# A change to a kernel

A Trainium2 kernel in raw Bass. Each change is traced through the code before it is run; then its result is given, and at the end why.

## The inputs

From the reference program:

~~~python
kernel_name = 'mk_lm_tower_d1_tok_ids1024_r4_69df43'
~~~

The reference program's inputs, by name, type and shape:

~~~text
x: int32 [32, 512]
L0_tok_W: float32 [256, 50257]
L0_attn_Win_f: float32 [1024, 256]
L0_attn_convw_f: float32 [512, 4]
L0_attn_convb_f: float32 [512]
L0_attn_Wx_f: float32 [80, 512]
L0_attn_Wdt_f: float32 [512, 16]
L0_attn_bdt_f: float32 [512]
L0_attn_Alog_f: float32 [512, 32]
L0_attn_Dp_f: float32 [512]
L0_attn_Wout_f: float32 [256, 512]
L0_attn_ln_g_f: float32 [256]
L0_attn_ln_b_f: float32 [256]
L0_attn_Win_b: float32 [1024, 256]
L0_attn_convw_b: float32 [512, 4]
L0_attn_convb_b: float32 [512]
L0_attn_Wx_b: float32 [80, 512]
L0_attn_Wdt_b: float32 [512, 16]
L0_attn_bdt_b: float32 [512]
L0_attn_Alog_b: float32 [512, 32]
L0_attn_Dp_b: float32 [512]
L0_attn_Wout_b: float32 [256, 512]
L0_attn_ln_g_b: float32 [256]
L0_attn_ln_b_b: float32 [256]
L0_attn_Wfuse: float32 [256, 512]
L0_attn_bfuse: float32 [256]
L0_ffn_ln1_weight: float32 [256]
L0_ffn_ln1_bias: float32 [256]
L0_ffn_ln2_weight: float32 [256]
L0_ffn_ln2_bias: float32 [256]
L0_ffn_qkv_weight: float32 [384, 256]
L0_ffn_proj_weight: float32 [256, 256]
L0_ffn_router_weight: float32 [256, 8]
L0_ffn_moe_w1: float32 [8, 256, 512]
L0_ffn_moe_w2: float32 [8, 512, 256]
~~~

## The kernel

This version passes the check below. Parts that the changes do not touch are left out, as marked.

~~~python
import numpy as np
from collections import namedtuple
from contextlib import ExitStack
import concourse.bass as bass
from concourse import mybir
F32 = mybir.dt.float32
F32R = mybir.dt.float32r
BF16 = mybir.dt.bfloat16
I32 = mybir.dt.int32
U32 = mybir.dt.uint32
ALU = mybir.AluOpType
ACT = mybir.ActivationFunctionType
# ... lines 13 to 15 left out
KD = DM // P
DI = 512
MD = DI // P
NP = MD // 2
# ... lines 20 to 25 left out
SEQ = 512
NSEQ = 32
# ... lines 28 to 30 left out
DIRS = 2
# ... lines 32 to 35 left out
def mamba_stage(nc, tok_ids, table, w, h1_dram):
    ctx = ExitStack()
    with ctx:
        def sb(name, shape, dt=F32):
            return ctx.enter_context(nc.sbuf_tensor(name, shape, dt))
        def sem(name):
            return ctx.enter_context(nc.semaphore(name))
# ... lines 43 to 51 left out
        dp = [sb(f"dp{d}", [P, MD]) for d in range(DIRS)]
# ... lines 53 to 66 left out
        ids = sb("ids", [P, (NSEQ + 2) * TT], I32)
# ... lines 68 to 78 left out
        uc = [sb(f"uc{d}", [P, MD, SEQ]) for d in range(DIRS)]
# ... lines 80 to 86 left out
        wk = sb("wk", [P, MD, SEQ])
        yz = sb("yz", [P, MD, SEQ])
        qq = sb("qq", [P, MD, SEQ])
# ... lines 90 to 98 left out
        dall = sb("dall", [P, 1])
# ... lines 100 to 103 left out
        pss = ctx.enter_context(nc.psum_tensor("pss", [P, SEQ], F32))
        po = [ctx.enter_context(nc.psum_tensor(f"po{i}", [P, SEQ], F32)) for i in range(KD)]
        bc_dram = [nc.dram_tensor(f"bc{d}", [2 * NS, SEQ], F32).ap() for d in range(DIRS)]
# ... lines 107 to 113 stand in the diff
        def wait_apart(eng, semaphore, value):
            value = value if isinstance(value, int) else eng.to_reg(value)
            eng.wait_ge(S["c_tab"], 1)
            eng.wait_ge(semaphore, value)
# ... lines 118 to 123 left out
        def weights(eng, d):
# ... lines 125 to 134 left out
            for dst, name in ((convb, "convb"), (bdt, "bdt"), (dp, "Dp"), (lng, "ln_g")):
# ... lines 136 to 142 left out
        def _(sp):
            sp.dma_start(ids[:], tok_ids).then_inc(S["ld_ids"], 16)
            weights(sp, 0)
            def broadcast(t, d):
                if not (isinstance(t, int) and t < 2):
                    wait_apart(sp, S["hc_ok"], t - 1)
# ... lines 149 to 156 left out
            def more_states(t, d):
                wait_apart(sp, S["fl_ok"], 3 * t + 3)
                go = sp.value_load(live[0:1, d:d + 1], min_val=0, max_val=1)
                with sp.If(go > 0):
                    with sp.Fori(1, NS) as n:
                        c = sp.snap(sp_count)
                        if not (isinstance(t, int) and t == 0):
                            sp.wait_ge(S["hc_ok"], t)
# ... lines 165 to 184 left out
            with sp.Fori(1, NSEQ - 1) as s:
                slots(s)
            last = NSEQ - 1
# ... lines 188 to 190 left out
            sp.wait_ge(S["h1_st"], 16 * NSEQ)
            sp.wait_ge(S["bcast"], 16 * (2 * NSEQ + 1))
        @block.gpsimd
        def _(pool):
            pool.memset(ones[:], 1.0).then_inc(S["c_tab"], 1)
            pool.wait_ge(S["c_tab"], 1)
            pool.memset(eps[:], EPS).then_inc(S["c_tab"], 1)
            pool.wait_ge(S["c_tab"], 2)
            pool.memset(neg_half[:], -0.5).then_inc(S["c_tab"], 1)
            pool.wait_ge(S["c_tab"], 3)
            pool.memset(ident[:], 0.0).then_inc(S["c_tab"], 1)
            pool.wait_ge(S["c_tab"], 4)
            pool.affine_select(out=ident[:], in_=ident[:], compare_op=ALU.not_equal, fill=1.0, base=0,
                               pattern=[[-1, P]], channel_multiplier=1).then_inc(S["c_tab"], 1)
            pool.wait_ge(S["c_tab"], 5)
            pool.affine_select(out=smask0[:], in_=ones[0:NS, :], compare_op=ALU.is_gt, fill=0.0, base=0,
                               pattern=[[0, P]], channel_multiplier=1).then_inc(S["c_tab"], 1)
            pool.wait_ge(S["c_tab"], 6)
            pool.wait_ge(S["ld_ids"], 16)
            def gather(s):
                if not (isinstance(s, int) and s == 0):
                    pool.wait_ge(S["gath"], 16 * TT * s)
                    pool.wait_ge(S["xn_ok"], TT * s)
                    pool.wait_ge(S["h0_ok"], s)
                pool.tensor_copy(idc[:], ids[:, bass.ds(s * TT, TT)]).then_inc(S["idc_ok"], 1)
                wait_apart(pool, S["idc_ok"], s + 1)
                for j in range(TT):
                    pool.indirect_dma_start(out=g[:, j, :], out_offset=None, in_=table,
                                            in_offset=bass.IndirectOffsetOnAxis(ap=idc[:, j:j + 1].bitcast(U32), axis=0)
                                            ).then_inc(S["gath"], 16)
            def ln_scale(s):
                wait_apart(pool, S["st_ok"], s + 1)
                if not (isinstance(s, int) and s == 0):
                    wait_apart(pool, S["xn_ok"], TT * s)
                pool.tensor_scalar(r4[:], mv[:, :, 1], 1.0, EPS, ALU.mult, ALU.add).then_inc(S["lnv_ok"], 1)
                pool.tensor_scalar(nmean[:], mv[:, :, 0], -1.0, 0.0, ALU.mult, ALU.add).then_inc(S["lnv_ok"], 1)
                pool.wait_ge(S["lnv_ok"], 2 * s + 2)
                pool.tensor_tensor(rstd[:], r4[:], neg_half[:], ALU.pow).then_inc(S["lnr_ok"], 1)
                pool.wait_ge(S["lnr_ok"], 2 * s + 1)
                pool.tensor_tensor(shift[:], nmean[:], rstd[:], ALU.mult).then_inc(S["lnr_ok"], 1)
# ... lines 231 to 235 left out
            def keep_residual(s):
                if not (isinstance(s, int) and s < 2):
                    pool.wait_ge(S["h1_st"], 16 * (s - 1))
                pool.wait_ge(S["prep_v"], 3 * DIRS + 2)
                pool.wait_ge(S["gath"], 16 * TT * (s + 1))
                pool.tensor_tensor(h0c[:, bass.ds(s % 2, 1)].squeeze(1), g[:],
                                   cvec[:].unsqueeze(1).to_broadcast([P, TT, DM]), ALU.add).then_inc(S["h0_ok"], 1)
            def add_rows(t, d, s):
                wait_apart(pool, S["fin_ok"], TT * (t + 1))
                wait_apart(pool, S["h1_st"], 16 * (s + 1))
                if not (isinstance(t, int) and t == 0):
                    wait_apart(pool, S["acc"], 16 * t)
# ... lines 248 to 284 stand in the diff
            add_rows(2 * NSEQ - 2, 0, NSEQ - 1)
            row_scale(2 * NSEQ - 1)
            add_rows(2 * NSEQ - 1, 1, NSEQ - 1)
            pool.wait_ge(S["acc"], 16 * DIRS * NSEQ)
            pool.wait_ge(S["gath"], 16 * TT * (NSEQ + 2))
        @block.scalar
        def _(act):
            weights(act, 1)
            def scan_weights():
# ... lines 294 to 299 left out
                for d in range(DIRS):
                    act.activation(amat[d][:], amat[d][:], ACT.Copy, scale=-1.0).then_inc(S["prep_a"], 1)
                act.wait_ge(S["prep_a"], 3 * DIRS)
            def row_var(t):
# ... lines 304 to 306 left out
                act.activation(r2[:], pss[:, 0:TT], ACT.Identity, bias=eps[:], scale=1.0 / DM).then_inc(S["rv_ok"], 1)
            def ln_apply(s):
# ... lines 309 to 311 left out
                for j in range(TT):
                    act.activation(xn[:, j, :], g[:, j, :], ACT.Identity, bias=shift[:, j:j + 1],
                                   scale=rstd[:, j:j + 1]).then_inc(S["xn_ok"], 1)
            def xt_copy(s):
                for k in range(KD):
                    act.wait_ge(S["xt_ps"], KD * s + k + 1)
                    act.activation(xt[0][:, k, :], pj[k][:], ACT.Copy).then_inc(S["xt_ok"], 1)
            def last_tap_and_bias(t, d, tiles):
                tap = TAPS - 1
# ... lines 321 to 327 stand in the diff
            def z_silu(t, d, tiles):
                for m in tiles:
                    act.wait_ge(S["z_ps"], MD * t + m + 1)
                    if not (isinstance(t, int) and t < 2):
                        act.wait_ge(S["yz_ok"], NP * (t - 2) + m // 2 + 1)
                    act.activation(zs[d][:, m, :], pj[m][:], ACT.Silu).then_inc(S["z_ok"], 1)
            def uc_silu(t, d, tiles):
                for m in tiles:
                    act.wait_ge(S["cv"], PAD * MD * t + last_tap(m))
                    act.activation(uc[d][:, m, :], uc[d][:, m, :], ACT.Silu).then_inc(S["uc_ok"], 1)
            def xd_copy(t, d):
                act.wait_ge(S["xd_ps"], t + 1)
                if not (isinstance(t, int) and t < 2):
                    act.wait_ge(S["xd_st"], 16 * (t - 1))
                act.activation(xd[d][0:NXR, :], px[0:NXR, :], ACT.Copy).then_inc(S["xd_ok"], 1)
            def v_copy(t, d, tiles):
# ... lines 344 to 350 stand in the diff
                                   ).then_inc(S["v_ok"], 1)
            def softplus_abs(t, halves=range(NP)):
                for h in halves:
                    mm = slice(2 * h, 2 * h + 2)
                    act.wait_ge(S["v_ok"], MD * t + 2 * h + 2)
                    if not (isinstance(t, int) and t == 0):
                        act.wait_ge(S["g_ok"], NP * (t - 1) + h + 1)
                    act.activation(lg[:, mm, :], v[:, mm, :], ACT.Abs).then_inc(S["vc_ok"], 1)
            def softplus_exp(t, halves=range(NP)):
                for h in halves:
                    mm = slice(2 * h, 2 * h + 2)
                    act.wait_ge(S["vc_ok"], NP * t + h + 1)
                    if not (isinstance(t, int) and t == 0):
                        act.wait_ge(S["h_ok"], MD * (t - 1) + 2 * h + 2)
                    act.activation(y[:, mm, :], lg[:, mm, :], ACT.Exp, scale=-1.0).then_inc(S["y_ok"], 1)
            def softplus_sum(t, halves=range(NP)):
                for h in halves:
                    mm = slice(2 * h, 2 * h + 2)
# ... lines 369 to 374 stand in the diff
                    mm = slice(2 * h, 2 * h + 2)
                    act.wait_ge(S["w_ok"], NP * t + h + 1)
                    act.activation(lg[:, mm, :], wk[:, mm, :], ACT.Ln).then_inc(S["l_ok"], 1)
            def decays(t, d):
# ... lines 379 to 386 stand in the diff
                    act.activation(fo[:, k, :], po[k][:], ACT.Copy).then_inc(S["fo_ok"], 1)
                    act.activation(sq[:, k, :], po[k][:], ACT.Square).then_inc(S["sq_ok"], 1)
            def finish(t, d):
# ... lines 390 to 392 left out
                for j in range(TT):
                    act.wait_ge(S["f_ps"], 2 * t + j // 2 + 1)
                    act.activation(fb[d][:, j, :], po[j // 2][:, (j % 2) * DM:(j % 2 + 1) * DM], ACT.Copy,
                                   scale=r3[:, j:j + 1]).then_inc(S["fin_ok"], 1)
            def more_states(t, d):
                wait_apart(act, S["fl_ok"], 3 * t + 3)
                go = act.value_load(live[0:1, d:d + 1], min_val=0, max_val=1)
                with act.If(go > 0):
                    with act.Fori(1, NS) as n:
                        c = act.snap(act_count)
                        for m in range(MD):
                            act.wait_ge(S["e_h"], c * MD + m + 1)
                            act.wait_ge(S["h_ok"], MD * t + m + 1)
                            act.activation(y[:, m, :], v[:, m, :], ACT.Exp, scale=amat[d][:, m, bass.ds(n, 1)]
                                           ).then_inc(S["e_da"], 1)
                        act.reg_add(act_count, act_count, 1)
                    wait_apart(act, S["e_y"], act.snap(act_count) * MD + 1)
                with act.Else():
# ... lines 411 to 429 stand in the diff
            ln_apply(0)
            xt_copy(0)
# ... lines 432 to 438 stand in the diff
            softplus_abs(0)
# ... lines 440 to 450 stand in the diff
                    if d == 0:
                        xt_copy(s + 1)
                    softplus_exp(t + 1, (0,))
# ... lines 454 to 456 left out
                    if not (first and d == 0):
                        row_var(t - 1)
                    softplus_log(t + 1, (0,))
                    softplus_sum(t + 1, (1,))
# ... lines 461 to 470 stand in the diff
        def _(pe):
            mm = nc.tensor.matmul
            pe.wait_ge(S["c_tab"], 5)
            def fused_bias():
# ... lines 475 to 480 left out
                mm(po[0][:, 0:DM], ones[0:1, :], bfus[:], start=False, stop=True).then_inc(S["ct_ok"], 1)
# ... lines 482 to 489 left out
            def in_proj(t, d, half, tiles):
                ps = ("u_ps", "z_ps")[half]
                for m in tiles:
                    if half == 1:
                        pe.wait_ge(S["a_ok"], MD * t + m + 1)
                        pe.wait_ge(S["cv"], PAD * MD * t + last_tap(m))
                    elif not (isinstance(t, int) and t == 0):
                        pe.wait_ge(S["v_ok"], MD * (t - 1) + m + 1)
                    c = half * DI + m * P
                    for k in range(KD):
                        for n, (wp, xp) in enumerate(PARTS):
# ... lines 501 to 513 stand in the diff
                    pe.wait_ge(S["z_ok"], MD * t + m + 1)
                    rows = slice(DT_ROWS[m % 2], DT_ROWS[m % 2] + RK)
                    mm(pj[m][:], wdt[d][rows, m * P:(m + 1) * P], xd[d][rows, :], start=True, stop=True
                       ).then_inc(S["dt_ps"], 1)
            def dead_sums(t, d):
                pe.wait_ge(S["xm_ok"], t + 1)
                for m in range(MD):
                    i = mm(px[:, m:m + 1], wdta[d][2 * NS:NX, m * P:(m + 1) * P], xmax[2 * NS:NX, :],
                           start=True, stop=True)
                i.then_inc(S["qd_ps"], 1)
            def dead_count(t):
                pe.wait_ge(S["gt_ok"], 2 * t + 2)
                mm(px[:, 8:8 + MD], ones[:], dgt[:], start=True, stop=True).then_inc(S["cnt_ps"], 1)
            def state_sum(t):
                pe.wait_ge(S["bc_ok"], t + 1)
                if not (isinstance(t, int) and t < 2):
                    pe.wait_ge(S["rv_ok"], t - 1)
# ... lines 531 to 538 stand in the diff
                        pe.wait_ge(S["yz_ok"], NP * t + m // 2 + 1)
                        i = mm(po[k][:], wout[d][:, m, k * P:(k + 1) * P], yz[:, m, :],
                               start=(m == 0), stop=(m == MD - 1))
                    i.then_inc(S["o_ps"], 1)
            def row_squares(t, last=False):
                pe.wait_ge(S["sq_ok"], KD * (t + 1))
                if not last:
                    pe.wait_ge(S["q_ok"], NP * (t + 2))
                for j in range(TT):
                    for k in range(KD):
# ... lines 549 to 558 stand in the diff
                            i = mm(po[h][:, jj * DM:(jj + 1) * DM], fo[:, k, j * P:(j + 1) * P], wfus[d][:, k, :],
                                   start=(k == 0), stop=(k == KD - 1))
# ... lines 561 to 586 stand in the diff
            in_proj(0, 0, 0, range(MD))
            fused_bias()
            front(0, 0, 0, False, 0)
            pe.wait_ge(S["prep_w"], 1)
            def slots(s, first):
                for d in range(DIRS):
                    t = 2 * s + d
                    front(t + 1, 1 - d, s + 1, d == 0, 1 if first and d == 0 else 2)
            slots(0, True)
            with pe.Fori(1, NSEQ) as s:
                slots(s, False)
            fusion(2 * NSEQ - 1, 1)
            row_squares(2 * NSEQ - 1, True)
        @block.vector
        def _(dve):
            tt, ts, stt = nc.vector.tensor_tensor, nc.vector.tensor_scalar, nc.vector.scalar_tensor_tensor
            dve.wait_ge(S["c_tab"], 6)
# ... lines 604 to 608 left out
            def bias_rows():
                weights_in(dve)
                for d in range(DIRS):
                    for k in range(KD):
                        c = d * KD + k
                        i = ts(fo[:, 0, c * P:(c + 1) * P], ones[:], lnb[d][:, k:k + 1], None, ALU.mult)
# ... lines 615 to 619 left out
            def out_weights():
                for d in range(DIRS):
                    nc.vector.tensor_reduce(wmean[:, d, :], wout[d][:], AX_X, ALU.add).then_inc(S["prep_v"], 1)
                dve.wait_ge(S["prep_v"], 3 * DIRS)
                ts(wmean[:], wmean[:], 1.0 / DM, None, ALU.mult).then_inc(S["prep_v"], 1)
                dve.wait_ge(S["prep_v"], 3 * DIRS + 1)
                dve.wait_ge(S["ct_ok"], 1)
                nc.vector.tensor_copy(cvec[:], po[0][:, 0:DM]).then_inc(S["prep_v"], 1)
                for d in range(DIRS):
                    for m in range(MD):
                        ts(wout[d][:, m, :], wout[d][:, m, :], wmean[:, d, m:m + 1], None, ALU.subtract)
                    for k in range(KD):
                        ts(wfus[d][:, k, :], wfus[d][:, k, :], lng[d][:, k:k + 1], None, ALU.mult)
                    tt(alb[d][:], almin[d][:], bdt[d][:], ALU.add)
# ... lines 634 to 636 left out
            def ln_stats(s):
                dve.wait_ge(S["gath"], 16 * TT * (s + 1))
                if not (isinstance(s, int) and s == 0):
                    dve.wait_ge(S["xn_ok"], TT * s)
                for j in range(TT):
                    i = nc.vector.bn_stats(stats[:, j, :], g[:, j, :])
                i.then_inc(S["gt2"], 1)
                wait_apart(dve, S["gt2"], s + 1)
                for j in range(TT):
                    i = nc.vector.bn_aggr(mv[:, j, :], stats[:, j, :])
                i.then_inc(S["st_ok"], 1)
# ... lines 648 to 651 left out
            def conv(t, d):
                for pair, n in ((0, 0), (0, 1), (0, 2), (1, 0), (1, 1), (1, 2)):
                    tap = TAPS - 2 - n
                    late, early = slice(n + 1, SEQ), slice(0, SEQ - n - 1)
                    to, of = (late, early) if d == 0 else (early, late)
                    for m in (2 * pair, 2 * pair + 1):
# ... lines 658 to 661 left out
                        stt(uc[d][:, m, to], pj[m][:, of], convw[d][:, m, tap:tap + 1], uc[d][:, m, to],
                            ALU.mult, ALU.add).then_inc(S["cv"], 1)
            def bc_product(t, d):
                dve.wait_ge(S["xd_ok"], t + 1)
                if not (isinstance(t, int) and t == 0):
                    dve.wait_ge(S["s_ps"], t)
                    dve.wait_ge(S["qd_ps"], t)
                tt(bcp[:], px[NS:2 * NS, :], xd[d][0:NS, :], ALU.mult).then_inc(S["bc_ok"], 1)
                nc.vector.tensor_reduce(xmax[2 * NS:NX, :], xd_rows(d), AX_X, ALU.max,
                                        apply_absolute_value=True).then_inc(S["xm_ok"], 1)
            def dead_test(t, d):
                dve.wait_ge(S["qd_ps"], t + 1)
                if not (isinstance(t, int) and t == 0):
                    dve.wait_ge(S["cnt_ps"], t)
                tt(dgt[:], alb[d][:], px[:, 0:MD], ALU.subtract).then_inc(S["gt_ok"], 1)
                dve.wait_ge(S["gt_ok"], 2 * t + 1)
                stt(dgt[:], dgt[:], DEAD_LOG, alok[d][:], ALU.is_gt, ALU.mult).then_inc(S["gt_ok"], 1)
            def dead_mask(t, d):
                dve.wait_ge(S["cnt_ps"], t + 1)
                nc.vector.tensor_reduce(dct[:], px[:, 8:8 + MD], AX_X, ALU.add).then_inc(S["fl_ok"], 1)
                dve.wait_ge(S["fl_ok"], 3 * t + 1)
                ts(dall[:], dct[:], DI - 0.5, None, ALU.is_gt).then_inc(S["fl_ok"], 1)
                ts(live[0:1, d:d + 1], dct[0:1, :], DI - 0.5, None, ALU.is_le).then_inc(S["fl_ok"], 1)
            def pairs():
                return [(h, slice(2 * h, 2 * h + 2)) for h in range(NP)]
            def over_pair(row):
                return row.unsqueeze(1).to_broadcast([P, 2, SEQ])
            def softplus(t):
                for h, mm in pairs():
                    dve.wait_ge(S["w_ok"], NP * t + h + 1)
                    dve.wait_ge(S["l_ok"], NP * t + h + 1)
                    stt(wk[:, mm, :], wk[:, mm, :], 1.0, lg[:, mm, :], ALU.subtract, ALU.subtract
                        ).then_inc(S["g_ok"], 1)
                    dve.wait_ge(S["g_ok"], NP * t + h + 1)
                    tt(wk[:, mm, :], y[:, mm, :], wk[:, mm, :], ALU.subtract).then_inc(S["d0_ok"], 1)
            def softplus_end(t):
                dve.wait_ge(S["d0_ok"], NP * (t + 1))
                stt(v[:], v[:], 0.0, wk[:], ALU.max, ALU.add).then_inc(S["dt_ok"], 1)
            def scan(t, d):
                step = slice(None) if d == 0 else slice(None, None, -1)
                for m in range(MD):
                    dve.wait_ge(S["da_ok"], MD * t + m + 1)
                    dve.wait_ge(S["tp_ok"], MD * t + m + 1)
                    nc.vector.tensor_tensor_scan(tp[:, m, step], y[:, m, step], tp[:, m, step], 0.0, ALU.mult, ALU.add
                                                 ).then_inc(S["h_ok"], 1)
            def dead_part(t, d):
# ... lines 708 to 719 stand in the diff
                   ).then_inc(S["hc_ok"], 1)
            def more_states(t, d):
                wait_apart(dve, S["fl_ok"], 3 * t + 3)
                go = dve.value_load(live[0:1, d:d + 1], min_val=0, max_val=1)
                step = slice(None) if d == 0 else slice(None, None, -1)
                with dve.If(go > 0):
                    with dve.Fori(1, NS) as n:
# ... lines 727 to 730 left out
                        for m in range(MD):
                            at = MD * c + m + 1
                            dve.wait_ge(S["e_y"], at)
                            tt(eh, wk[:, m, :], bb[1 - d][:, 0, :], ALU.mult).then_inc(S["e_tp"], 1)
                            dve.wait_ge(S["e_tp"], at)
                            dve.wait_ge(S["e_da"], at)
                            nc.vector.tensor_tensor_scan(sq[:, 0, step], y[:, m, step], sq[:, 0, step], 0.0, ALU.mult, ALU.add
                                                         ).then_inc(S["e_h"], 1)
# ... lines 739 to 745 stand in the diff
                with dve.Else():
                    dve.nop()
# ... lines 748 to 754 stand in the diff
                    dve.wait_ge(S["o_ps"], KD * t)
                dve.wait_ge(S["z_ok"], MD * (t + 1))
                for h, mm in pairs():
                    dve.wait_ge(S["yv_ok"], NP * t + h + 1)
                    tt(yz[:, mm, :], tp[:, mm, :], zs[d][:, mm, :], ALU.mult).then_inc(S["yz_ok"], 1)
# ... lines 760 to 762 left out
            dve.nop().then_inc(S["e_y"], 1)
            split_win(0)
            ln_stats(0)
# ... lines 766 to 771 stand in the diff
            dead_test(0, 0)
            dead_mask(0, 0)
            softplus(0)
            softplus_end(0)
            def slots(s):
# ... lines 777 to 784 stand in the diff
                    outputs(t, d)
                    more_states(t, d)
                    if d == 0:
# ... lines 788 to 793 stand in the diff
                    softplus_end(t + 1)
            slots(0)
            with dve.Fori(1, NSEQ) as s:
# ... lines 797 to 814 left out
X_ROWS = NSEQ * SEQ + PAIR
# ... lines 816 to 820 left out
NTILE = NSEQ * SEQ // P
FF = 512
MF = FF // P
CAP = -(-NSEQ * SEQ * TOP * 5 // (NE * 4))
HALF = 256
HT = HALF // P
MAX_PAIRS = NSEQ * SEQ // PAIR
# ... lines 828 to 830 left out
def attention_stage(nc, w, h1_dram, out, xd_dram, moe):
    ctx = ExitStack()
    with ctx:
        def sb(name, shape, dt=F32):
            return ctx.enter_context(nc.sbuf_tensor(name, shape, dt))
# ... lines 836 to 875 left out
        before = sb("a_before", [P, P], BF16)
# ... lines 877 to 881 left out
        first = sb("a_first", [P, TT])
# ... lines 883 to 913 left out
        S = {n: ctx.enter_context(nc.semaphore("a_" + n)) for n in names}
        block = ctx.enter_context(nc.Block())
        def wait_apart(eng, *waits):
            waits = [(s, v if isinstance(v, int) else eng.to_reg(v)) for s, v in waits]
            eng.wait_ge(S["c0"], 1)
            for semaphore, value in waits:
                if not (isinstance(value, int) and value <= 0):
                    eng.wait_ge(semaphore, value)
# ... lines 922 to 924 left out
        h1_v = h1_dram.rearrange("(s b) c -> b s c", s=NSEQ)
        out_v = out[0:NSEQ * SEQ, :].rearrange("(s b) c -> b s c", s=NSEQ)
        @block.sync
        def _(sp):
# ... lines 929 to 963 left out
            for c in range(NCH + 1):
# ... lines 965 to 967 left out
                if c == 3:
                    sp.wait_ge(S["tab"], TABLES_R)
                    sp.dma_start(out[NSEQ * SEQ:NSEQ * SEQ + PAIR, :].rearrange("(p j) c -> p j c", p=P),
# ... lines 971 to 979 left out
        def _(pool):
# ... lines 981 to 998 left out
            rows = slice(GD, GD + S_A)
# ... lines 1000 to 1029 left out
            def scales1(c):
                wait_apart(pool, (S["st1"], 2 * c + 2), (S["core_ok"], TT * c))
                pool.tensor_scalar(ve[:, 0, :], mv[:, :, 1], 1.0, EPS, ALU.mult, ALU.add).then_inc(S["rq1"], 1)
                pool.tensor_scalar(ve[:, 1, :], mv[:, :, 1], 1.0 + EPS, EPS * EPS, ALU.mult, ALU.add
# ... lines 1034 to 1038 left out
                pool.tensor_tensor(root[:], ve[:, 1, :], rs1[:, 1, :], ALU.mult).then_inc(S["root_ok"], 1)
                pool.wait_ge(S["root_ok"], c + 1)
                pool.tensor_tensor(step[:, c * TT:(c + 1) * TT], root[:], rs1[:, 0, :], ALU.mult
                                   ).then_inc(S["step_ok"], 1)
            def scales2(c):
                wait_apart(pool, (S["st2"], 2 * c + 2), (S["x2_ok"], TT * c))
                pool.tensor_scalar(ve2[:], mv2[:, :, 1], 1.0, EPS, ALU.mult, ALU.add).then_inc(S["ve2"], 1)
# ... lines 1046 to 1049 left out
            def normalise(c):
                for n, i in enumerate(BANKS):
                    pool.wait_ge(S["rc_ok"], 4 * c + n + 1)
                    pool.tensor_tensor(ss[:, 4 * i:4 * i + 4], ss[:, 4 * i:4 * i + 4], per_row(rs, i),
                                       ALU.mult).then_inc(S["p_ok"], 1)
            def base(c):
# ... lines 1056 to 1058 left out
                pool.tensor_tensor(bs[:], hh[:], h1[c % RING][:], ALU.add).then_inc(S["bs_ok"], 1)
            def send(c, tiles=range(TT)):
                wait_apart(pool, (S["rt"], ROUTES * (c + 1)))
                for j in tiles:
# ... lines 1063 to 1066 left out
            def routing_tables():
# ... lines 1068 to 1072 left out
                for q in range(4):
                    rows = slice(S_A * q, S_A * (q + 1))
                    for g in range(4):
                        cols = slice(S_A * g, S_A * (g + 1))
# ... lines 1077 to 1079 left out
                        if q >= g:
                            pool.tensor_scalar(later[rows, cols], ident[rows, rows], -1.0, None, ALU.mult
# ... lines 1082 to 1095 left out
                pool.iota(zero[:, :, TOKEN], [[1, PAIR // P]], base=NSEQ * SEQ, channel_multiplier=PAIR // P,
# ... lines 1097 to 1121 left out
        def _(act):
            act.wait_ge(S["ld_w"], 16 * 5)
            def lt_copy(c):
                for k in range(KD):
                    act.wait_ge(S["t1_ps"], KD * c + k + 1)
                    act.activation(lt[:, k, :], B[k][:], ACT.Identity, bias=lnb[:, 0, k:k + 1],
                                   scale=lnw[:, 0, k:k + 1]).then_inc(S["lt_ok"], 1)
            def q_copy(c, q):
                act.wait_ge(S["qk_ps"], QT * c + q // 2 + 1)
                after(act, "s_ps", 4 * c)
                rows = slice(GD * (q % 2), GD * (q % 2 + 1))
                act.activation(qt[0:GD, :, q, :], B[q // 2][rows, :].rearrange("p (b s) -> p b s", b=BB), ACT.Copy
                               ).then_inc(S["qk_ok"], 1)
            def k_copy(c, heads=range(NG)):
                act.wait_ge(S["qk_ps"], QT * (c + 1))
                after(act, "s_ps", 4 * c)
                for g in heads:
                    act.activation(kb[0:GD, :, g, :], B[2][0:GD, :].rearrange("p (b s) -> p b s", b=BB), ACT.Copy,
                                   scale=gmask[:, g:g + 1]).then_inc(S["qk_ok"], 1)
            def vs_copy(c):
# ... lines 1142 to 1144 left out
                act.activation(vs[GD:P], each.to_broadcast([GD, BB, NG, S_A]), ACT.Copy).then_inc(S["qk_ok"], 1)
            def exp(c, n):
                i = BANKS[n]
                act.wait_ge(S["sub_ok"], 4 * c + n + 1)
                act.activation(ss[:, 4 * i:4 * i + 4], ss[:, 4 * i:4 * i + 4], ACT.Exp, scale=HD ** -0.5
                               ).then_inc(S["ex_ok"], 1)
            def pt_copy(c, banks):
                for n in banks:
# ... lines 1153 to 1155 left out
                    act.activation(pt[:, 4 * i:4 * i + 4, :], A[i][:].rearrange("p (b n) -> p b n", b=4), ACT.Copy
                                   ).then_inc(S["pt_ok"], 1)
            def ao_copy(c, half):
                for n in (2 * half, 2 * half + 1):
# ... lines 1160 to 1163 left out
                    for h in range(2):
                        dst = ao[GD * h:GD * (h + 1), :, i * P:(i + 1) * P].rearrange("p q (b s) -> p q b s", b=4)
                        act.activation(dst, src[:, 2 * h:2 * h + 2], ACT.Copy).then_inc(S["ao_ok"], 1)
            def x2t_copy(c):
                for k in range(KD):
                    act.wait_ge(S["t2_ps"], KD * c + k + 1)
                    after(act, "lg_ps", c)
                    act.activation(x2t[:, k, :], A[2 + k][:], ACT.Identity, bias=lnb[:, 1, k:k + 1],
                                   scale=lnw[:, 1, k:k + 1]).then_inc(S["x2t_ok"], 1)
# ... lines 1173 to 1215 left out
            act.activation(moe.w1[0][0][:], moe.w1s[0][:], ACT.Copy).then_inc(S["hi_ok"], 1)
            act.activation(moe.w2[0][0][:], moe.w2s[0][:], ACT.Copy).then_inc(S["hi_ok"], 1)
# ... lines 1218 to 1374 left out
        def _(dve):
            tt, ts, stt = nc.vector.tensor_tensor, nc.vector.tensor_scalar, nc.vector.scalar_tensor_tensor
# ... lines 1377 to 1392 left out
            def v_copy(c):
                for i in range(2):
                    dve.wait_ge(S["v_ps"], 2 * c + i + 1)
                    after(dve, "av_ps", 2 * c)
                    tt(vb[:, 8 * i:8 * i + 8, :], B[V_BANK[i]][:].rearrange("p (b n) -> p b n", b=8),
                       vmask[:].unsqueeze(1).to_broadcast([P, 8, NG * HD]), ALU.mult).then_inc(S["v_ok"], 1)
# ... lines 1399 to 1452 left out
            def pick_experts(c):
# ... lines 1454 to 1456 left out
                for k in range(TOP):
# ... lines 1458 to 1462 left out
                    stt(flag[:], flag[:], float(NE), per_expert(expert), ALU.mult, ALU.add).then_inc(S["rt"], 1)
# ... lines 1464 to 1468 left out
                    if k == 0:
                        stt(rest[:], hot[0][:], MASKED, lgc[:], ALU.mult, ALU.add).then_inc(S["rt"], 1)
                        dve.wait_ge(S["rt"], ROUTES * c + n + 6)
                    n += 6
                tt(both[:], hot[0][:], hot[1][:], ALU.add).then_inc(S["rt"], 1)
                tt(both_all[:, bass.ds(c * TT, TT), :], hot[0][:], hot[1][:], ALU.add).then_inc(S["rt"], 1)
                tt(gap[:], top[:, 1, :], top[:, 0, :], ALU.subtract).then_inc(S["rt"], 1)
            def next_rows(c):
# ... lines 1477 to 1480 left out
                tt(seen[:], seen[:], B[3][:, 2 * TT * NE:(2 * TT + 1) * NE], ALU.add).then_inc(S["rt"], 1)
            def place(c):
                at = ROUTES * c + PICKS
                for k in range(TOP):
                    tt(hrow[k][:], hot[k][:], row[:], ALU.mult).then_inc(S["rt"], 1)
                dve.wait_ge(S["od_ok"], c + 1)
                ts(whole[:], odds[:], 1.0, None, ALU.add).then_inc(S["rt"], 1)
                for k in range(TOP):
                    dve.wait_ge(S["rt"], at + 3 + k)
                    nc.vector.tensor_reduce(dest[:, k, :], hrow[k][:], AX_X, ALU.add).then_inc(S["rt"], 1)
                dve.wait_ge(S["rt"], at + 5)
                nc.vector.reciprocal(first[:], whole[:]).then_inc(S["rt"], 1)
                ts(token[:], token[:], float(BB), None, ALU.add).then_inc(S["rt"], 1)
# ... lines 1494 to 1497 left out
                tt(xs[c % SENDS][:, :, SECOND], odds[:], first[:], ALU.mult).then_inc(S["rt"], 1)
# ... lines 1499 to 1502 left out
                tt(xs[c % SENDS][:, :, AHEAD], first[:], xs[c % SENDS][:, :, SECOND], ALU.subtract).then_inc(S["rt"], 1)
# ... lines 1504 to 1509 left out
            def slot(c):
                first = isinstance(c, int) and c == 0
# ... lines 1512 to 1542 left out
            def routing():
# ... lines 1544 to 1552 left out
                tt(planf[:, 1, :], B[0][0:1, NE:2 * NE], row0[0:1, :], ALU.add).then_inc(S["seq"], 1)
                n += 2
                dve.wait_ge(S["seq"], n)
                nc.vector.tensor_reduce(turns[:], over[:], AX_X, ALU.add).then_inc(S["seq"], 1)
                n += 1
                dve.wait_ge(S["seq"], n)
                ts(planf[:, 0, :], turns[0:1, :], 1.0, None, ALU.add).then_inc(S["seq"], 1)
# ... lines 1560 to 1572 left out
                for i in range(2):
                    part = A[2 + i][:].rearrange("p (t e) -> p t e", e=NE)
                    rows = rank[:, half * i:half * (i + 1), :]
                    tt(rows, rows, part, ALU.add).then_inc(S["seq"], 1)
                    n += 1
                dve.wait_ge(S["seq"], n)
                tt(rank[:], rank[:], base_of.unsqueeze(1).to_broadcast(block_shape), ALU.add).then_inc(S["seq"], 1)
# ... lines 1580 to 1589 left out
                ts(moe.kept[:], inside_of, -0.5, None, ALU.add).then_inc(S["seq"], 1)
# ... lines 1591 to 1594 left out
def expert_stage(nc, w1_dram, w2_dram, lnw_dram, xd_dram, out, moe):
    ctx = ExitStack()
    with ctx:
        def sb(name, shape, dt=F32):
            return ctx.enter_context(nc.sbuf_tensor(name, shape, dt))
# ... lines 1600 to 1616 left out
        S = {n: ctx.enter_context(nc.semaphore("e_" + n)) for n in names}
        block = ctx.enter_context(nc.Block())
        def wait_apart(eng, *waits):
            waits = [(S[s], v if isinstance(v, int) else eng.to_reg(v)) for s, v in waits]
            eng.wait_ge(S["c0"], 1)
            for semaphore, value in waits:
                eng.wait_ge(semaphore, value)
# ... lines 1624 to 1657 left out
        def _(pool):
# ... lines 1659 to 1674 left out
            def turn(pair, i, c, q):
                for n in range(2):
                    pool.wait_ge(S["y_ok"], HT * (2 * q + n + 3))
                    wait_apart(pool, ("to_ok", 2 * q + n + 1))
                    for j in range(HT):
                        pool.indirect_dma_start(out=out, out_offset=bass.IndirectOffsetOnAxis(
                            ap=to[n][:, j:j + 1].bitcast(U32), axis=0), in_=y[n][:, j, :], in_offset=None,
                            compute_op=ALU.add).then_inc(S[f"st{n}"], 16)
# ... lines 1683 to 1734 left out
        def _(act):
# ... lines 1736 to 1741 left out
            def move(q, n):
                act.wait_ge(S["t_ps"], 2 * q + n + 3)
                act.wait_ge(S["xt_ok"], 2 * q + n + 1)
                for k in range(KD):
                    o = act.activation(xf[n][:, k, :], pt[n][:, k, :], ACT.Identity, bias=ln[:, 1, k:k + 1],
                                       scale=ln[:, 0, k:k + 1])
# ... lines 1748 to 1777 left out
        def _(dve):
            tt, ts, stt = nc.vector.tensor_tensor, nc.vector.tensor_scalar, nc.vector.scalar_tensor_tensor
# ... lines 1780 to 1827 left out
def build(nc, h, out):
# ... lines 1829 to 1832 left out
    with ExitStack() as ctx:
        def sb(name, shape, dt=F32):
            return ctx.enter_context(nc.sbuf_tensor(name, shape, dt))
# ... lines 1836 to 1897 left out
~~~

## The check

Each version is built for the chip and then run in the instruction-level simulator with its race detector on. The run must end, and the outputs must be finite and agree with the reference within bounds. A version can fail by a data race, a semaphore race, a deadlock, NaN or inf, wrong values, a read of memory that it has not written, or a refusal by the build. The simulator fills memory that was never written with NaN and refuses most reads of bytes that still belong to an earlier tile.

## Change 1, to the kernel above

~~~diff
--- before.py
+++ after.py
@@ -107,7 +107,7 @@
         names = """c_tab cv xl_ok ld_win0 ld_win1 ld_w0 ld_w1 ld_ids prep_a win_ok split
           rows_ok prep_w prep_v idc_ok gath st_ok lnv_ok lnr_ok xn_ok xt_ps xt_ok h0_ok
           u_ps a_ok z_ps z_ok uc_ok xd_ps xd_ok bc_ok bcast xd_st dt_ps v_ok vc_ok y_ok l_ok w_ok g_ok
-          d0_ok dt_ok dtu_ok tp_ok da_ok h_ok hc_ok q_ok q2_ok yv_ok yz_ok xm_ok qd_ps gt_ok ct_ok cnt_ps
+          d0_ok dt_ok dtu_ok tp_ok da_ok h_ok hc_ok q_ok du_ok mix0 mix1 yv_ok yz_ok xm_ok qd_ps gt_ok ct_ok cnt_ps
           fl_ok s_ps o_ps fo_ok sq_ok ss_ps rv_ok rr_ok f_ps fin_ok h1_st acc gt2 e_bc e_da e_tp e_h e_hc e_y""".split()
         S = {n: sem("m_" + n) for n in names}
         block = ctx.enter_context(nc.Block())
@@ -248,37 +248,46 @@
                 pool.wait_ge(S["c_tab"], 1)
                 dst = h1_dram[bass.ds(s * SEQ, SEQ), :].rearrange("(j p) c -> p j c", p=P)
                 pool.dma_start(dst, fb[d][:], accum_op=ALU.add).then_inc(S["acc"], 16)
-            def scan_inputs(t, d, tiles=range(MD)):
+            def scan_inputs(t, d):
+                pool.wait_ge(S["dt_ok"], t + 1)
+                for m in range(MD):
+                    pool.tensor_tensor(wk[:, m, :], v[:, m, :], uc[d][:, m, :], ALU.mult).then_inc(S["dtu_ok"], 1)
                 pool.wait_ge(S["bcast"], 16 * (t + 1))
-                for m in tiles:
-                    pool.wait_ge(S["dt_ok"], t + 1)
-                    pool.tensor_tensor(wk[:, m, :], v[:, m, :], uc[d][:, m, :], ALU.mult).then_inc(S["dtu_ok"], 1)
+                for m in range(MD):
                     pool.wait_ge(S["dtu_ok"], MD * t + m + 1)
                     if not (isinstance(t, int) and t == 0):
                         pool.wait_ge(S["yz_ok"], NP * (t - 1) + m // 2 + 1)
                     pool.tensor_tensor(tp[:, m, :], wk[:, m, :], bb[d][:, 0, :], ALU.mult).then_inc(S["tp_ok"], 1)
+            def add_input(t, d):
+                for h in range(NP):
+                    mm = slice(2 * h, 2 * h + 2)
+                    wait_apart(pool, S["q_ok"], NP * t + h + 1)
+                    wait_apart(pool, S["du_ok"], MD * t + 2 * h + 2)
+                    pool.wait_ge(S["c_tab"], 1)
+                    pool.dma_start(qq[:, mm, :].rearrange("p m n -> p (m n)"),
+                                   uc[d][:, mm, :].rearrange("p m n -> p (m n)"), accum_op=ALU.add
+                                   ).then_inc(S[f"mix{h}"], 16)
             gather(0)
             ln_scale(0)
             keep_residual(0)
             gather(1)
+            ln_scale(1)
             scan_inputs(0, 0)
             def slots(s, first):
                 for d in range(DIRS):
                     t = 2 * s + d
-                    if d == 0:
-                        ln_scale(s + 1)
+                    add_input(t, d)
                     if not first:
                         add_rows(t - 2, d, s - 1)
+                    if d == 0:
+                        pool.wait_ge(S["hc_ok"], t + 1)
+                        keep_residual(s + 1)
+                    else:
+                        gather(s + 2)
+                        ln_scale(s + 2)
                     if not (first and d == 0):
                         row_scale(t - 1)
-                    if d == 0:
-                        scan_inputs(t + 1, 1, range(2))
-                        keep_residual(s + 1)
-                        scan_inputs(t + 1, 1, range(2, MD))
-                    else:
-                        pool.wait_ge(S["gt_ok"], 2 * t + 4)
-                        gather(s + 2)
-                        scan_inputs(t + 1, 0)
+                    scan_inputs(t + 1, 1 - d)
             slots(0, True)
             with pool.Fori(1, NSEQ) as s:
                 slots(s, False)
@@ -321,7 +330,7 @@
                 for m in tiles:
                     act.wait_ge(S["u_ps"], MD * t + m + 1)
                     if not (isinstance(t, int) and t < 2):
-                        act.wait_ge(S["q2_ok"], MD * (t - 2) + m + 1)
+                        act.wait_ge(S[f"mix{m // 2}"], 16 * (t - 1))
                         act.wait_ge(S["dtu_ok"], MD * (t - 2) + m + 1)
                     act.activation(uc[d][:, m, :], pj[m][:], ACT.Identity, bias=convb[d][:, m:m + 1],
                                    scale=convw[d][:, m, tap:tap + 1]).then_inc(S["a_ok"], 1)
@@ -344,7 +353,6 @@
                 for m in tiles:
                     act.wait_ge(S["dt_ps"], MD * t + m + 1)
                     if not (isinstance(t, int) and t == 0):
-                        act.wait_ge(S["q_ok"], NP * (t - 1) + m // 2 + 1)
                         act.wait_ge(S["dtu_ok"], MD * (t - 1) + m + 1)
                         act.wait_ge(S["da_ok"], MD * (t - 1) + m + 1)
                     act.activation(v[:, m, :], pj[m][:], ACT.Identity, bias=bdt[d][:, m:m + 1]
@@ -369,6 +377,7 @@
                     act.wait_ge(S["y_ok"], NP * t + h + 1)
                     if not (isinstance(t, int) and t == 0):
                         act.wait_ge(S["tp_ok"], MD * (t - 1) + 2 * h + 2)
+                        act.wait_ge(S["q_ok"], NP * (t - 1) + h + 1)
                     act.activation(wk[:, mm, :], y[:, mm, :], ACT.Identity, bias=1.0).then_inc(S["w_ok"], 1)
             def softplus_log(t, halves=range(NP)):
                 for h in halves:
@@ -379,8 +388,13 @@
                 for m in range(MD):
                     act.wait_ge(S["dt_ok"], t + 1)
                     act.activation(y[:, m, :], v[:, m, :], ACT.Exp, scale=amat[d][:, m, 0:1]).then_inc(S["da_ok"], 1)
-            def project_copies(t):
-                for k in range(KD):
+            def skip(t, d, tiles):
+                for m in tiles:
+                    act.wait_ge(S["dtu_ok"], MD * t + m + 1)
+                    act.activation(uc[d][:, m, :], uc[d][:, m, :], ACT.Copy, scale=dp[d][:, m:m + 1]
+                                   ).then_inc(S["du_ok"], 1)
+            def project_copies(t, parts):
+                for k in parts:
                     act.wait_ge(S["o_ps"], KD * t + k + 1)
                     if not (isinstance(t, int) and t == 0):
                         act.wait_ge(S["f_ps"], 2 * t)
@@ -411,19 +425,25 @@
                     act.nop()
             act_count = act.alloc_register("act_states")
             act.reg_mov(act_count, 0)
-            def front(t, d, s_next=None):
+            def front(t, d, copies):
                 uc_silu(t, d, range(2))
+                if copies:
+                    project_copies(t - 2, range(1))
+                if not (isinstance(t, int) and t == 0):
+                    skip(t - 1, 1 - d, range(2))
                 z_silu(t, d, range(2))
                 uc_silu(t, d, range(2, MD))
+                if not (isinstance(t, int) and t == 0):
+                    skip(t - 1, 1 - d, range(2, MD))
+                if copies:
+                    project_copies(t - 2, range(1, KD))
+                z_silu(t, d, range(2, MD))
                 xd_copy(t, d)
-                z_silu(t, d, range(2, MD))
+                act.preload_act_table_set("natural_log_exp_and_others")
+            def back(t, d, s_next=None):
+                last_tap_and_bias(t + 1, 1 - d, range(MD))
                 if s_next is not None:
                     ln_apply(s_next)
-                act.preload_act_table_set("natural_log_exp_and_others")
-            def back(t, d, copies):
-                last_tap_and_bias(t + 1, 1 - d, range(MD))
-                if copies:
-                    project_copies(t - 1)
                 decays(t, d)
                 act.preload_act_table_set("silu_and_others")
             act.wait_ge(S["c_tab"], 2)
@@ -432,7 +452,7 @@
             act.preload_act_table_set("silu_and_others")
             weights_in(act)
             last_tap_and_bias(0, 0, range(MD))
-            front(0, 0)
+            front(0, 0, False)
             scan_weights()
             act.wait_ge(S["win_ok"], DIRS)
             v_copy(0, 0, range(MD))
@@ -440,11 +460,11 @@
             softplus_exp(0)
             softplus_sum(0)
             softplus_log(0)
-            back(0, 0, False)
+            back(0, 0, 1)
             def slots(s, first):
                 for d in range(DIRS):
                     t = 2 * s + d
-                    front(t + 1, 1 - d, s + 1 if d == 0 else None)
+                    front(t + 1, 1 - d, not (first and d == 0))
                     more_states(t, d)
                     v_copy(t + 1, 1 - d, range(MD))
                     softplus_abs(t + 1, (0,))
@@ -461,10 +481,11 @@
                     softplus_log(t + 1, (1,))
                     if not (first and d == 0):
                         finish(t - 1, 1 - d)
-                    back(t + 1, 1 - d, True)
+                    back(t + 1, 1 - d, s + 2 if d == 1 else None)
             slots(0, True)
             with act.Fori(1, NSEQ) as s:
                 slots(s, False)
+            project_copies(2 * NSEQ - 1, range(KD))
             row_var(2 * NSEQ - 1)
             finish(2 * NSEQ - 1, 1)
         @block.tensor
@@ -501,13 +522,14 @@
                             i = mm(pj[m][:], win[d][wp][:, k, c:c + P], xt[xp][:, k, :],
                                    start=(k == 0 and n == 0), stop=(k == KD - 1 and n == 2))
                     i.then_inc(S[ps], 1)
-            def x_dbl(t, d):
+            def x_dbl(t, d, tiles):
                 if not (isinstance(t, int) and t == 0):
                     pe.wait_ge(S["fl_ok"], 3 * t)
-                for m in range(MD):
+                for m in tiles:
                     pe.wait_ge(S["uc_ok"], MD * t + m + 1)
                     i = mm(px[0:NXR, :], wx[d][:, m, :], uc[d][:, m, :], start=(m == 0), stop=(m == MD - 1))
-                i.then_inc(S["xd_ps"], 1)
+                if MD - 1 in tiles:
+                    i.then_inc(S["xd_ps"], 1)
             def dt_proj(t, d):
                 pe.wait_ge(S["xd_ok"], t + 1)
                 for m in range(MD):
@@ -531,8 +553,8 @@
                 if not (isinstance(t, int) and t == 0):
                     pe.wait_ge(S["q_ok"], NP * t)
                 mm(pss[:], smask0[:], bcp[:], start=True, stop=True).then_inc(S["s_ps"], 1)
-            def out_proj(t, d):
-                for k in range(KD):
+            def out_proj(t, d, parts):
+                for k in parts:
                     if k == 0 and not (isinstance(t, int) and t == 0):
                         pe.wait_ge(S["fin_ok"], TT * t)
                     for m in range(MD):
@@ -549,10 +571,10 @@
                         i = mm(pss[:, j:j + 1], sq[:, k, j * P:(j + 1) * P], ones[:, 0:1],
                                start=(k == 0), stop=(k == KD - 1))
                 i.then_inc(S["ss_ps"], 1)
-            def fusion(t, d):
+            def fusion(t, d, halves=range(2)):
                 pe.wait_ge(S["fo_ok"], KD * (t + 1))
                 pe.wait_ge(S["sq_ok"], KD * (t + 1))
-                for h in range(2):
+                for h in halves:
                     for jj in range(2):
                         j = 2 * h + jj
                         for k in range(KD):
@@ -561,26 +583,30 @@
                     i.then_inc(S["f_ps"], 1)
             def front(t, d, s_next, turn, back):
                 in_proj(t, d, 1, range(2))
+                x_dbl(t, d, range(2))
+                in_proj(t, d, 1, range(2, MD))
+                x_dbl(t, d, range(2, MD))
                 if back > 1:
-                    fusion(t - 2, d)
-                x_dbl(t, d)
-                in_proj(t, d, 1, range(2, MD))
+                    fusion(t - 2, d, (0,))
                 dt_proj(t, d)
-                if back > 1:
-                    row_squares(t - 2)
                 if turn:
                     turn_x(s_next)
+                if back > 1:
+                    fusion(t - 2, d, (1,))
+                    row_squares(t - 2)
                 if isinstance(t, int) and t == 0:
                     pe.wait_ge(S["prep_a"], DIRS)
-                dead_sums(t, d)
-                if isinstance(t, int) and t == 0:
                     pe.wait_ge(S["win_ok"], DIRS)
                 pe.wait_ge(S["xl_ok"], KD * (s_next + 1))
-                in_proj(t + 1, 1 - d, 0, range(MD))
+                in_proj(t + 1, 1 - d, 0, range(2))
+                dead_sums(t, d)
+                in_proj(t + 1, 1 - d, 0, range(2, MD))
                 dead_count(t)
+                if back > 0:
+                    out_proj(t - 1, 1 - d, range(1))
                 state_sum(t)
                 if back > 0:
-                    out_proj(t - 1, 1 - d)
+                    out_proj(t - 1, 1 - d, range(1, KD))
             turn_x(0)
             pe.wait_ge(S["win_ok"], 1)
             pe.wait_ge(S["xl_ok"], KD)
@@ -708,12 +734,9 @@
                 dve.wait_ge(S["s_ps"], t + 1)
                 dve.wait_ge(S["fl_ok"], 3 * t + 2)
                 for h, mm in pairs():
-                    stt(qq[:, mm, :], over_pair(pss[:]), dall[:], v[:, mm, :], ALU.mult, ALU.mult
+                    dve.wait_ge(S["dtu_ok"], MD * t + 2 * h + 2)
+                    stt(qq[:, mm, :], over_pair(pss[:]), dall[:], wk[:, mm, :], ALU.mult, ALU.mult
                         ).then_inc(S["q_ok"], 1)
-                for m in range(MD):
-                    dve.wait_ge(S["q_ok"], NP * t + m // 2 + 1)
-                    stt(qq[:, m, :], qq[:, m, :], dp[d][:, m:m + 1], uc[d][:, m, :], ALU.add, ALU.mult
-                        ).then_inc(S["q2_ok"], 1)
             def outputs(t, d):
                 dve.wait_ge(S["h_ok"], MD * (t + 1))
                 tt(tp[:], tp[:], bb[d][:, 1, :].unsqueeze(1).to_broadcast([P, MD, SEQ]), ALU.mult
@@ -739,7 +762,7 @@
                             dve.wait_ge(S["e_h"], at + 1)
                             tt(eh, eh, bb[1 - d][:, 1, :], ALU.mult).then_inc(S["e_hc"], 1)
                             dve.wait_ge(S["e_hc"], at)
-                            dve.wait_ge(S["q2_ok"], MD * (t + 1))
+                            dve.wait_ge(S[f"mix{m // 2}"], 16 * (t + 1))
                             tt(qq[:, m, :], qq[:, m, :], eh, ALU.add).then_inc(S["e_y"], 1)
                         dve.reg_add(dve_count, dve_count, 1)
                     wait_apart(dve, S["e_y"], dve.snap(dve_count) * MD + 1)
@@ -748,7 +771,7 @@
             def sums(t):
                 for h, mm in pairs():
                     dve.wait_ge(S["hc_ok"], t + 1)
-                    dve.wait_ge(S["q2_ok"], MD * t + 2 * h + 2)
+                    dve.wait_ge(S[f"mix{h}"], 16 * (t + 1))
                     tt(tp[:, mm, :], tp[:, mm, :], qq[:, mm, :], ALU.add).then_inc(S["yv_ok"], 1)
             def gate(t, d):
                 if not (isinstance(t, int) and t == 0):
@@ -766,6 +789,7 @@
             bias_rows()
             xt_low(0)
             conv(0, 0)
+            ln_stats(1)
             split_win(1)
             bc_product(0, 0)
             out_weights()
@@ -777,8 +801,6 @@
                 for d in range(DIRS):
                     t = 2 * s + d
                     conv(t + 1, 1 - d)
-                    if d == 0:
-                        ln_stats(s + 1)
                     dead_part(t, d)
                     scan(t, d)
                     bc_product(t + 1, 1 - d)
@@ -788,6 +810,8 @@
                         xt_low(s + 1)
                     sums(t)
                     gate(t, d)
+                    if d == 1:
+                        ln_stats(s + 2)
                     dead_test(t + 1, 1 - d)
                     softplus(t + 1)
                     dead_mask(t + 1, 1 - d)
~~~

### Trace

1. Hunks in order.
 - Names: `q2_ok` is dropped; `du_ok mix0 mix1` are added.
 - Pool `scan_inputs`: loops split, `tiles` gone. New `add_input` DMA-accumulates `uc[d]` into `qq`. `ln_scale(1)` joins the prologue. The slot order becomes add_input, add_rows, then `keep_residual` or `gather`+`ln_scale(s + 2)`, row_scale, scan_inputs.
 - ACT `last_tap_and_bias`: waits `mix{m//2}` instead of `q2_ok`.
 - ACT `v_copy` loses its `q_ok` wait; `softplus_sum` gains one.
 - ACT: new `skip` (in-place scale of `uc`); `project_copies` split by k; `front`/`back` rearranged, with `ln_apply` now in `back`, starting with `back(0, 0, 1)`.
 - PE: `x_dbl`, `out_proj` and `fusion` split and reordered (banks px, po, pss, pj).
 - DVE: `dead_part` reads `wk` instead of `v` and loses its second loop. `more_states` and `sums` wait `mix`. `ln_stats(1)` goes after `conv(0, 0)`, and in the slots `ln_stats(s + 2)` follows `gate` at d==1.

2. Semaphore names. `q2_ok` had readers in last_tap, `more_states` and `sums`, and all three printed waits are changed. `du_ok` is raised MD per turn by `skip`; `mix0` and `mix1` are raised by 16 per turn. Can `mix0` hold two DMAs in flight? The DMA for t+1 waits `q_ok` of t+1, raised by DVE after `sums(t)`, which waits `S[f"mix{h}"], 16 * (t + 1)`. Only one is in flight on each name.

3. `uc[d]` in place. `skip(t)` waits `dtu_ok` at MD*t+m+1, so Pool's product has read the tile. PE's `x_dbl(t)` also reads it, but ACT's `xd_copy(t)` in the earlier front waited `xd_ps` t+1. The DMA read waits `du_ok` MD*t+2h+2. The overwrite by last_tap(t+2) waits `16 * (t' - 1)` with t'=t+2, that is 16(t+1), the count that turn t's DMA brings. For t'=2 that is 16. The buffer is covered.

4. `qq`. DVE writes it, the DMA is issued after `q_ok` NP*t+h+1, and `sums` waits the full 16(t+1). The Trainium skill's DMA page warns that an accumulate reads its destination and writes it later with nothing holding the bytes in between. Here the only other writers are `dead_part`, before issue, and `more_states`, which waits `mix`. The accumulate is issued from GpSimd, as that page requires.

5. `wk` and `v`. `dead_part` now reads `wk` after `dtu_ok` MD*t+2h+2. The next writer of `wk` is `softplus_sum(t+1)`, which waits `q_ok` NP*t+h+1, `tp_ok`, and (through ACT's more_states) `e_y`. The readers of `v` are closed by `dtu_ok` and `da_ok` in `v_copy`, and those in ACT's `more_states` by its wait on `e_y`.

6. PE order for a middle turn, front(t). `x_dbl` starts the px group at m=0 and ends it at m=3; between the halves only `in_proj` runs, into pj. `fusion(t-2,(0,))` waits `fo_ok` KD*(t-1), given by `project_copies(t-2)` inside ACT's front(t), before `xd_copy(t)`. ACT's path there needs z_ps and uc only, which PE has already issued. `out_proj(t-1)` waits `fin_ok` TT*(t-1), from `finish(t-2)` in the preceding ACT slot. No cycle is seen here.

7. The moved LayerNorm work, prologue first. Pool runs in program order:
 - `gather(0)`, no wait on earlier turns; `gath` reaches 16*4 = 64.
 - `ln_scale(0)`: `st_ok` 1, from `ln_stats(0)`, which DVE runs early.
 - `keep_residual(0)`: `pool.wait_ge(S["prep_v"], 3 * DIRS + 2)`, that is 8.
 - `gather(1)`: `gath` 64, `xn_ok` 4, `h0_ok` 1; brings `gath` to 128.
 - `ln_scale(1)`: `st_ok` 2.

8. DVE in program order: `ln_stats(0)`, `bias_rows()`, `xt_low(0)`, `conv(0, 0)`, `ln_stats(1)`, `split_win(1)`, `bc_product(0, 0)`, `out_weights()`. Where does `ln_stats(1)` stop? Its first line is `dve.wait_ge(S["gath"], 16 * TT * (s + 1))` = 16*4*2 = 128. Only `gather` raises `gath`, and `gather(0)` gives just 64, so the wait needs `gather(1)`.

9. Does Pool reach `gather(1)`? It must pass `prep_v` >= 8. Inside `out_weights`, two reduces come before `dve.wait_ge(S["prep_v"], 3 * DIRS)` (6), `ts(wmean...)` makes 7 by the next wait `3 * DIRS + 1`, and `nc.vector.tensor_copy(cvec[:], po[0][:, 0:DM])` makes 8. So four increments precede `out_weights`, two short of the reduces' 6. Part of `bias_rows` is left out, but the printed waits fix the count, and `keep_residual` reads `cvec`, which only that copy writes. The eighth increment lies in `out_weights`.

10. Could another route bring it? `gather(1)` also waits `h0_ok` 1, whose increment is the last instruction of `keep_residual(0)`, itself behind `prep_v`. Pool's queue is in order, so `gather(1)` cannot pass it, and DVE cannot pass its wait inside `ln_stats(1)` to reach `out_weights`. The cycle is DVE on `gath` 128, then Pool on `prep_v` 8, then DVE's own later copy. In the version before, `ln_stats(1)` stood in `slots(0)`, after `out_weights()`, so the same waits made no ring.

11. The rest of the LayerNorm change. In a middle slot, `gather(s + 2)` waits `xn_ok` TT*(s+2) and `h0_ok` s+2, met by the previous back and by `keep_residual(s + 1)`; `ln_stats(s + 2)` after `gate` then waits `gath` 16*4*(s+3), issued without needing that gate. At the last slot s=31 the ids buffer has (NSEQ + 2)*TT columns, and `gather(33)` reads columns 132 to 135 of 136. That part is consistent, but it is never reached.

12. Weighing. The ring between DVE and Pool stands on every schedule, in the prologue, before any `add_input` or `skip`. The instructions before it keep their old order and waits, so no race should be reported ahead of it. Forecast: the run stops with DVE waiting on `gath` 128 and Pool on `prep_v` 8, a deadlock.

Verdict before the run: it deadlocks (chance of passing: 2 in 100).

### Result

The version deadlocked.

~~~text
DeadlockException: Deadlock detected!
simulate(): machine quiescent with 5 timeline(s) still parked — deadlock:
  Core 0: DVE waits for PL, PL waits for DVE.
  The program has branches, so an instruction said to be still to come may never run.
  Core 0: DVE is stuck at I-2776 (EventSemaphore, just before kernel.py:668): m_gath (Sem115) is 64 and must be >= 128. PL I-533 (DMACopy, kernel.py:218) would add 16, but comes 6 instructions after I-523, where PL is stuck; 11 more instructions would add to it.
  Core 0: PL is stuck at I-523 (EventSemaphore, just before kernel.py:241): m_prep_v (Sem113) is 4 and must be >= 8. DVE I-2794 (TensorReduce, kernel.py:648) would add 1, but comes 14 instructions after I-2776, where DVE is stuck; 3 more instructions would add to it.
  Core 0: PE is stuck at I-2044 (EventSemaphore, just before kernel.py:522): m_win_ok (Sem109) is 1 and must be >= 2. DVE I-2790 (TensorTensor, kernel.py:634) would add 1, but comes 11 instructions after I-2776, where DVE is stuck.
  Core 0: ACT is stuck at I-969 (EventSemaphore, just before kernel.py:358): m_win_ok (Sem109) is 1 and must be >= 2. DVE I-2790 (TensorTensor, kernel.py:634) would add 1, but comes 11 instructions after I-2776, where DVE is stuck.
  Core 0: SP is stuck at I-68 (DMACopy, kernel.py:156): m_h0_ok (Sem122) is 0 and must be >= 1. PL I-524 (TensorTensor, kernel.py:241) would add 1, but comes 1 instruction after I-523, where PL is stuck; 2 more instructions would add to it.
~~~

## Trying a fix

Steps 8 to 10 already found this fault: DVE stops on `m_gath`, 64 of 128, inside `ln_stats(1)`; PL stops on `m_prep_v`, 4 of 8, in `keep_residual(0)`. The repair moves `ln_stats(1)` behind `out_weights()`, keeping `h0_ok` as guard of `g`.

~~~diff
--- before.py
+++ after.py
@@ -790,8 +790,8 @@
             xt_low(0)
             conv(0, 0)
-            ln_stats(1)
             split_win(1)
             bc_product(0, 0)
             out_weights()
+            ln_stats(1)
             dead_test(0, 0)
             dead_mask(0, 0)
~~~

DVE now raises `win_ok` to 2 and `prep_v` to 8 before it waits for `gath` 128, so Pool can pass `keep_residual(0)` and issue `gather(1)`. `ln_scale(1)` and `ln_apply(1)` then follow, and `dead_test(0, 0)` needs only PE work that does not depend on them. The remaining risk is a race or a ring in the reordered slots, which have not run at all; the printed waits appear to cover `uc`, `wk`, `qq` and `g`. Chance of passing: 80 in 100.

The patched version passed the check.

The run confirms the move: the cycle is gone and every turn completes, though the patched version was not run on a chip. It cures the fault and adds no wait. What it gives up is the place ahead of `split_win(1)`; `ln_stats(1)` still runs in the prologue, as the change wanted. The new slot order passed as a whole, and no run tested its hunks alone.

## Why change 1 failed

The deciding rule rests on the code and the message: each engine's stream runs in order, and each of the two waits needs an increment that lies behind the other. The Trainium skill describes the Vector and GpSimd queues as strictly in order and names unsatisfiable waits as a cause of hangs, so a chip would hang too (not run).

The trace in hindsight. Steps 8 to 10 decided it, with the right pair of waits. Step 6 is false twice. "ACT's path there needs z_ps and uc only": `skip` also waits `dtu_ok`, and `project_copies` waits `o_ps` and, after turn 0, `f_ps`. "`finish(t-2)` in the preceding ACT slot": it is in the same ACT slot as `front(t)`, after it, since that slot calls `front(t + 1, ...)` and then `finish(t - 1, ...)`. Step 12 is false where it says that the instructions before the ring keep their old order: in the prologue PE's `front` now splits `x_dbl` around `in_proj(t, d, 1, range(2, MD))`, and ACT's `front(0, 0, False)` runs `xd_copy` after the second `z_silu`, both ahead of the `win_ok` waits where those engines stopped. None of these errors touches the ring found. Step 9 inferred four earlier increments with part of `bias_rows` left out, and the message confirms it. The patched version keeps the new `add_input`, `skip` and PE order, so what steps 2 to 6 examined passed as a whole without a simulator complaint. Nothing printed shows whether the branch inside `more_states` was taken, so the run may not have tested the waits there.

To carry over. When a call is moved earlier on one engine, take each wait it carries and find the other engines' instructions that meet it. Then check that no wait ahead of those instructions needs, directly or through further engines, an increment that the first engine issues only after the call's new place.
